# A change to a kernel

A Trainium2 kernel in raw Bass. Each change is traced through the code before it is run; then its result is given, and at the end why.

## The inputs

From the reference program:

~~~python
kernel_name = 'mk_xattn_seq_d2_seqx_r2_98df86'
~~~

The reference program's inputs, by name, type and shape:

~~~text
x: float32 [16, 256, 512]
ctx_1024: float32 [16, 256, 512]
mask_BxSxS2_bk0: bool [16, 256, 256]
L0_xattn_qn_w: float32 [512]
L0_xattn_qn_b: float32 [512]
L0_xattn_cn_w: float32 [512]
L0_xattn_cn_b: float32 [512]
L0_xattn_n2_w: float32 [512]
L0_xattn_n2_b: float32 [512]
L0_xattn_q_w: float32 [512, 512]
L0_xattn_kv_w: float32 [512, 1024]
L0_xattn_proj_w: float32 [512, 512]
L0_xattn_proj_b: float32 [512]
L0_xattn_fc1_w: float32 [512, 2048]
L0_xattn_fc1_b: float32 [2048]
L0_xattn_fc2_w: float32 [2048, 512]
L0_xattn_fc2_b: float32 [512]
L1_xattn_Wq1: float32 [16, 512, 32]
L1_xattn_Wk1: float32 [16, 512, 32]
L1_xattn_Wv1: float32 [16, 512, 32]
L1_xattn_Wq2: float32 [16, 512, 32]
L1_xattn_Wk2: float32 [16, 512, 32]
L1_xattn_Wv2: float32 [16, 512, 32]
L1_xattn_ln1_g: float32 [512]
L1_xattn_ln1_b: float32 [512]
L1_xattn_ln2_g: float32 [512]
L1_xattn_ln2_b: float32 [512]
L1_xattn_ln3_g: float32 [512]
L1_xattn_ln3_b: float32 [512]
L1_xattn_fc1_w: float32 [512, 512]
L1_xattn_fc1_b: float32 [512]
L1_xattn_fc2_w: float32 [512, 512]
L1_xattn_fc2_b: float32 [512]
~~~

## The kernel

This version passes the check below. Parts that the changes do not touch are left out, as marked.

~~~python
from contextlib import ExitStack
import numpy as np
import concourse.bass as bass
from concourse import mybir
F32 = mybir.dt.float32
F32R = mybir.dt.float32r
BF16 = mybir.dt.bfloat16
I32 = mybir.dt.int32
U8 = mybir.dt.uint8
ALU = mybir.AluOpType
ACT = mybir.ActivationFunctionType
AX_X = mybir.AxisListType.X
P = 128
B, S, C = 16, 256, 512
# ... lines 15 to 17 left out
HC = P // DH
TT = S // P
HID = 4 * C
# ... lines 21 to 50 left out
class Signals(dict):
# ... lines 52 to 57 left out
    def close(self):
        self.nc.clear_and_free_semaphores(list(self.values()))
# ... lines 60 to 68 left out
def attention_phase(nc, kind, x_src, ctx_src, mask_src, dst, mats, vecs, keep):
    masked_ctx, causal, cross = kind == "mask", kind == "causal", kind == "cross"
# ... lines 71 to 74 left out
    with ExitStack() as ctx:
        def sb(name, shape, dt=F32):
            return ctx.enter_context(nc.sbuf_tensor(f"{kind}_{name}", shape, dt))
        def bank(name, dt=F32):
# ... lines 79 to 111 left out
        else:
# ... lines 113 to 125 left out
            n_norms = 2 if cross else 1
            minus_mean = [sb(f"minus_mean{i}", [P, TT]) for i in range(n_norms)]
            rstd = [sb(f"rstd{i}", [P, TT]) for i in range(n_norms)]
            g_rep = sb("g_rep", [P, C])
            b_rep = sb("b_rep", [P, C])
            stats = sb("stats", [P, TT, 6])
            mv = sb("mv", [P, TT, 2])
            half = sb("half", [P, TT])
        if causal:
            tri = sb("tri", [P, 3 * P])
        if cross:
            x2T = [sb(f"x2T_{part}", [P, KC, S], F32R) for part in ("hi", "lo")]
            h32 = sb("h32", [P, KC, S])
            hT = [sb(f"hT_{part}", [P, KC, S], F32R) for part in ("hi", "lo")]
            gb_col = sb("gb_col", [P, 2, KC])
            f1b = sb("f1b", [P, KC])
            f1c = sb("f1c", [P, KC])
            f2b = sb("f2b", [P, C])
            g3 = sb("g3", [P, C])
            b3 = sb("b3", [P, C])
            m0 = sb("m0", [P, TT])
        SC = [bank(f"scores{i}") for i in range(HC)]
        PT = bank("probsT")
        O = bank("attended")
        W0, W1 = bank("work0"), bank("work1")
        HALF = C // 2
        T_BANK = (W1, O) if causal else (SC[2], SC[3], SC[2], SC[3])
        QK_BANK = W1 if cross else W0
        V_BANK = W0 if cross else W1
        POST_BANK = (W1, O) if cross else (SC[2], O)
        PT_BANK = (SC[0], SC[1], PT, PT)
        STAGES = (probT[:, 0:4, :], probT[:, 4:8, :], prob[:].rearrange("p u t s -> p u (t s)"), stage[:],
                  probT[:, 0:4, :])
        Oz = O[:, S:2 * S].rearrange("p (t h d) -> p t h d", t=TT, h=HC)
        s = Signals(nc, kind)
        ctx.callback(s.close)
        def where_vecs():
            if masked_ctx:
                return [(wcol[:, i, :], v) for i, v in enumerate(vecs[0:4])] + [
                    (p_bias[:], vecs[4].partition_broadcast(P))]
            out = [(g_rep[:], vecs[0].partition_broadcast(P)), (b_rep[:], vecs[1].partition_broadcast(P))]
            if cross:
                out += [(f1b[:], vecs[2]), (f2b[:], vecs[3].partition_broadcast(P)),
                        (g3[:], vecs[4].partition_broadcast(P)), (b3[:], vecs[5].partition_broadcast(P))]
            return out
        NV = len(where_vecs()) + (2 if cross else 0)
        WIDTH = (P, S) if causal else (S, S)
        FROM = (0, P) if causal else (0, S)
        block = ctx.enter_context(nc.Block())
        @block.sync
        def _(sp):
            def load_rows(b, first=False):
                if not first:
                    hold(sp, s["t_ps"], NP * b, s)
                    if lengths:
                        hold(sp, s["x_seen"], b, s)
# ... lines 182 to 208 left out
            if cross:
# ... lines 210 to 213 left out
            def turn(b, prev=True, nxt=True, after=True, late=True):
# ... lines 215 to 222 left out
                if cross and late:
# ... lines 224 to 226 left out
                if not cross and prev:
# ... lines 228 to 237 left out
            if cross:
# ... lines 239 to 241 left out
        def _(pool):
# ... lines 243 to 288 left out
            def query0(b, c):
# ... lines 290 to 292 left out
                hold(pool, s["qk_lo"], n, s)
# ... lines 294 to 310 left out
            def last_norm(b):
# ... lines 312 to 315 left out
                for t in range(TT):
                    ins = pool.tensor_scalar(y[:, t], (y if cross else res)[:, t], minus_mean[i][:, t:t + 1],
# ... lines 318 to 322 left out
            def last_gain(b):
                gain, shift = (g3, b3) if cross else (g_rep, b_rep)
# ... lines 325 to 369 left out
            if cross:
# ... lines 371 to 373 left out
            if cross:
# ... lines 375 to 382 left out
        def _(act):
            def matrix_hi(i):
                act.wait_ge(s[f"stage_loaded{i}"], IT)
                for k in range(KC):
                    act.activation(W[0][:, i, k], STAGES[i][:, k], ACT.Copy, scale=-SCALE if i == 0 else 1.0
                                   ).then_inc(s["w_hi_done"], 1)
# ... lines 389 to 411 left out
            def values(b, h):
                act.wait_ge(s["v_ps"], 2 * b + h + 1)
                if not isinstance(b, int) or b > 0:
                    act.wait_ge(s["av_done"], KC * b - (0 if h else 2))
                act.activation(V[:, :, h * H // 2:(h + 1) * H // 2, :],
                               V_BANK[:].rearrange("p (t h d) -> p t h d", t=TT, d=DH), ACT.Copy
                               ).then_inc(s["v_ready"], 1)
            def exps(b, u):
                act.wait_ge(s["masked"], UNITS * b + u + 1)
                c, h = u // HC, u % HC
                for qt in range(TT):
                    w = WIDTH[qt]
                    ins = act.activation(prob[:, u % 4, qt, 0:w], SC[h][:, FROM[qt]:FROM[qt] + w], ACT.Exp,
                                         bias=low[:, u % 4, qt:qt + 1], scale=-1.0,
                                         accum_out=sums[:, c, qt, h:h + 1])
                ins.then_inc(s["exp_done"], 1)
            def copy(b, u):
                c = u // HC
                act.wait_ge(s["pt_ready"], UNITS * b + u + 1)
                if u % HC == 0 and (c >= 2 or not isinstance(b, int) or b > 0):
                    act.wait_ge(s["av_done"], KC * b + c - 1)
                n = sum(WIDTH)
                act.activation(probT[:, u % 8, 0:n], PT_BANK[u % HC][:, 0:n], ACT.Copy).then_inc(s["copied"], 1)
            def attended(b, c):
                n = KC * b + c + 1
                act.wait_ge(s["av_done"], n)
                if lengths:
                    act.wait_ge(s["nan_done"], n)
                    ins = act.activation(OT[:], O[:, 0:S], ACT.Identity, bias=nan0[:, c % KC:c % KC + 1])
                else:
                    ins = act.activation(OT[:], O[:, 0:S], ACT.Copy)
                ins.then_inc(s["ot_done"], 1)
            def post_hi(b, p):
                act.wait_ge(s["post_ps"], 2 * (b - 1) + p + 1)
                if cross:
                    for i in range(2):
                        ch = 2 * p + i
                        ins = act.activation(x2T[0][:, ch, :], POST_BANK[p][:, i * S:(i + 1) * S], ACT.Identity,
                                             scale=gb_col[:, 0, ch:ch + 1])
                else:
                    ins = act.activation(zT[0][:, 2 * p:2 * p + 2, :],
                                         POST_BANK[p][:].rearrange("p (c t) -> p c t", c=2), ACT.Copy)
                ins.then_inc(s["post_hi"], 1)
            def relu(b, p):
                act.wait_ge(s["f1_ps"], 2 * (b - 1) + p + 1)
                act.wait_ge(s["bias_done"], 1)
                for i in range(2):
                    m = 2 * p + i
                    ins = act.activation(h32[:, m, :], (W0 if p else W1)[:, i * S:(i + 1) * S], ACT.Relu,
                                         bias=f1c[:, m:m + 1])
# ... lines 462 to 501 stand in the diff
                    turned(b + 1, 3)
# ... lines 503 to 523 stand in the diff
                if prev:
                    copy(b, -1)
                if cur:
                    for u in (0, 1, 2):
                        exps(b, u)
                if prev:
                    attended(b, -1)
                if cur:
                    exps(b, 3)
                    copy(b, 0)
                    copy(b, 1)
                    qk(b, 2)
                    copy(b, 2)
                    copy(b, 3)
                    for u in (4, 5, 6):
                        exps(b, u)
                    attended(b, 0)
                    exps(b, 7)
                    values(b, 1)
                    copy(b, 4)
                    copy(b, 5)
                    qk(b, 3)
                if nxt:
# ... lines 547 to 551 left out
                if cur:
                    copy(b, 7)
                    for u in (8, 9, 10):
                        exps(b, u)
                    attended(b, 1)
                    exps(b, 11)
# ... lines 558 to 563 left out
                if cur:
                    copy(b, 11)
                    exps(b, 12)
                    exps(b, 13)
                if nxt:
                    values(b + 1, 0)
                if cur:
                    exps(b, 14)
                    attended(b, 2)
                    exps(b, 15)
# ... lines 574 to 579 left out
            def cross_turn(b, prev, cur, nxt):
                if prev:
                    copy(b, -1)
                if cur:
                    for u in (0, 1, 2):
                        exps(b, u)
                if prev:
                    attended(b, -1)
                if cur:
                    exps(b, 3)
# ... lines 590 to 592 left out
                    values(b, 0)
                    copy(b, 2)
                    copy(b, 3)
                    for u in (4, 5, 6):
                        exps(b, u)
                    attended(b, 0)
                    exps(b, 7)
# ... lines 600 to 605 left out
                if cur:
                    copy(b, 6)
                    copy(b, 7)
                    exps(b, 8)
# ... lines 610 to 612 left out
                if cur:
                    for u in (9, 10, 11):
                        exps(b, u)
                    values(b, 1)
# ... lines 617 to 622 left out
                if cur:
                    copy(b, 9)
                    attended(b, 1)
                if prev:
                    relu(b, 1)
                if cur:
                    copy(b, 10)
                    copy(b, 11)
                    for u in (12, 13, 14):
                        exps(b, u)
                    attended(b, 2)
                    exps(b, 15)
                if nxt:
                    qk(b + 1, 0)
                if cur:
                    copy(b, 12)
                    copy(b, 13)
                if nxt:
                    qk(b + 1, 1)
                if cur:
                    copy(b, 14)
            turn = {"mask": mask_turn, "causal": causal_turn, "cross": cross_turn}[kind]
            if masked_ctx:
                matrix_hi(0)
                act.wait_ge(s["vec_loaded"], IT * NV)
                turned(0, 0)
                turned(0, 1)
                matrix_hi(1)
                turned(0, 2)
                turned(0, 3)
# ... lines 653 to 659 stand in the diff
                turned(0, 1)
                for i in range(NM):
                    matrix_hi(i)
                qk(0, 0)
                values(0, 0)
                qk(0, 1)
            if cross:
                turned(0, 0)
                turned(0, 1)
                matrix_hi(0)
                turned(0, 2)
                turned(0, 3)
                matrix_hi(1)
                qk(0, 0)
                matrix_hi(2)
                qk(0, 1)
                matrix_hi(3)
                matrix_hi(4)
                act.wait_ge(s["vec_loaded"], IT * NV)
            turn(0, False, True, True)
            with act.Fori(1, B - 1) as b:
                turn(b, True, True, True)
            turn(B - 1, True, True, False)
            turn(B, True, False, False)
        @block.vector
        def _(dve):
            head = {"mask": 7, "causal": 15, "cross": 14}[kind]
            per = {"mask": 6, "causal": 18, "cross": 23}[kind]
# ... lines 688 to 692 left out
            def matrix_lo(i):
                for k in range(KC):
                    dve.wait_ge(s["w_hi_done"], KC * i + k + 1)
                    dve.scalar_tensor_tensor(out=W[1][:, i, k], in0=STAGES[i][:, k], scalar=-SCALE if i == 0 else 1.0,
                                             in1=W[0][:, i, k].bitcast(F32), op0=ALU.mult, op1=ALU.subtract
                                             ).then_inc(s["w_lo_done"], 1)
# ... lines 699 to 730 left out
            def qk_lo(b, c):
                r = c % 2
                G = QK_BANK
                dve.wait_ge(s["qk_hi"], KC * b + c + 1)
                dve.tensor_tensor(QK[:, r, 0:4:3, :], G[:].rearrange("p (a s) -> p a s", a=2),
                                  QK[:, r, 1:3, :].bitcast(F32), ALU.subtract).then_inc(s["qk_lo"], 1)
# ... lines 737 to 753 left out
            def minima(b, c, heads=range(HC)):
                for h in heads:
                    masks_and_minima(b, HC * c + h)
            def masks_and_minima(b, u):
# ... lines 758 to 760 left out
                if h == 0 and not cross:
                    hold(dve, s["s_ready"], KC * b + c + 1, s)
                if cross:
                    dve.wait_ge(s["s_ready"], KC * b + c + 1)
                    ins = dve.tensor_reduce(low[:, u % 4, :], SC[h][:].rearrange("p (t k) -> p t k", t=TT), AX_X,
                                            ALU.min)
                else:
                    for qt in range(TT):
                        at = slice(FROM[qt], FROM[qt] + WIDTH[qt])
                        extra = tri[:, at] if causal else mask[:, qt, :]
                        ins = dve.tensor_tensor_reduce(SC[h][:, at], SC[h][:, at], extra, 1.0, F32_MAX, ALU.add,
                                                       ALU.min, low[:, u % 4, qt:qt + 1])
                ins.then_inc(s["masked"], 1)
            def attended(b, c):
                dve.wait_ge(s["z_ps"], KC * b + c + 1)
                c = c % KC
                chain.done(dve.reciprocal(rs[:], sums[:, c]))
                chain.wait()
                if lengths:
                    chain.done(dve.tensor_tensor(rs[:], rs[:], m_cur[:].unsqueeze(2).to_broadcast([P, TT, HC]), ALU.mult))
                    chain.wait()
                dve.tensor_tensor(z[:, :, c * P:(c + 1) * P].rearrange("p t (h d) -> p t h d", h=HC),
                                  Oz, rs[:].unsqueeze(3).to_broadcast([P, TT, HC, DH]), ALU.mult
                                  ).then_inc(s["z_done"], 1)
# ... lines 785 to 812 left out
            def post_lo(b, p):
                dve.wait_ge(s["post_hi"], 2 * (b - 1) + p + 1)
                if cross:
                    for i in range(2):
                        ch = 2 * p + i
                        ins = dve.scalar_tensor_tensor(out=x2T[1][:, ch, :], in0=POST_BANK[p][:, i * S:(i + 1) * S],
# ... lines 819 to 821 left out
                else:
                    ins = dve.tensor_tensor(zT[1][:, 2 * p:2 * p + 2, :],
                                            POST_BANK[p][:].rearrange("p (c t) -> p c t", c=2),
                                            zT[0][:, 2 * p:2 * p + 2, :].bitcast(F32), ALU.subtract)
                ins.then_inc(s["post_lo"], 1)
            def project(b, t):
# ... lines 828 to 830 left out
                dve.tensor_tensor(res[:, t], W1[:], res[:, t], ALU.add).then_inc(s["proj_read"], 1)
# ... lines 832 to 836 left out
                dve.wait_ge(s["f1_act"], 2 * (b - 1) + p + 1)
                dve.tensor_copy(hT[0][:, sl, :], h32[:, sl, :]).then_inc(s["f1_hi"], 1)
                dve.wait_ge(s["f1_hi"], 2 * (b - 1) + p + 1)
                dve.tensor_tensor(hT[1][:, sl, :], h32[:, sl, :], hT[0][:, sl, :].bitcast(F32), ALU.subtract
                                  ).then_inc(s["f1_lo"], 1)
            def fed(b, t):
                if t == 0:
                    dve.wait_ge(s["stored"], IT * (b - 1) + 1)
                    dve.wait_ge(s["res_shifted"], b)
                dve.wait_ge(s["proj_ps"], TT * (b - 1) + t + 1)
                dve.tensor_tensor(y[:, t], W0[:], f2b[:], ALU.add).then_inc(s["proj_read"], 1)
                dve.wait_ge(s["proj_read"], TT * (b - 1) + t + 2)
                chain.done(dve.scalar_tensor_tensor(out=y[:, t], in0=y[:, t], scalar=m0[:, t:t + 1],
                                                    in1=res[:, t], op0=ALU.mult, op1=ALU.add))
                chain.wait()
                chain.done(dve.bn_stats(stats[:, t, :], y[:, t]))
                if t == TT - 1:
                    chain.hold(s)
                    dve.sem_inc(s["res_free"], 1)
            def rows_kept(b):
                chain.done(dve.tensor_copy(m_cur[:], m_next[:]))
                if causal:
                    chain.done(dve.tensor_copy(keep[:, bass.ds(b * TT, TT)], m_next[:]))
# ... lines 860 to 907 stand in the diff
                    cuts(b, 1)
                if prev:
                    attended(b, -1)
                if cur:
                    rows_kept(b)
                    qk_lo(b, 2)
                if prev:
                    add_z(b)
                if cur:
                    minima(b, 1)
                if prev:
                    row_stats()
                    ln_var(b, 0)
                if cur:
                    cuts(b, 2)
                    attended(b, 0)
                    qk_lo(b, 3)
                if nxt:
                    turned(b + 1, 0)
                    turned(b + 1, 1)
                if cur:
                    minima(b, 2)
                    cuts(b, 3)
                    attended(b, 1)
                if nxt:
                    qk_lo(b + 1, 0)
                if cur:
                    minima(b, 3)
# ... lines 936 to 939 left out
                if cur:
                    attended(b, 2)
                if nxt:
                    qk_lo(b + 1, 1)
            def cross_turn(b, prev, cur, nxt):
                if cur:
                    minima(b, 0)
                if nxt:
                    front(b + 1)
                if cur:
                    cuts(b, 1)
                    qk_lo(b, 2)
                if prev:
                    attended(b, -1)
# ... lines 954 to 959 left out
                if cur:
                    minima(b, 1)
# ... lines 962 to 964 left out
                if cur:
                    qk_lo(b, 3)
# ... lines 967 to 972 left out
                if cur:
                    attended(b, 0)
                if cur:
                    minima(b, 2, (0, 1, 2))
                if prev:
                    post_lo(b, 0)
                    post_lo(b, 1)
                    chain.done(dve.tensor_copy(m0[:], keep[:, bass.ds((b - 1) * TT, TT)]))
                    chain.wait()
                if cur:
                    minima(b, 2, (3,))
# ... lines 984 to 989 left out
                if cur:
                    attended(b, 1)
# ... lines 992 to 995 left out
                if cur:
                    minima(b, 3)
                if nxt:
                    qk_lo(b + 1, 0)
                if prev:
                    fed(b, 0)
                if cur:
                    attended(b, 2)
                if nxt:
                    cuts(b + 1, 0)
                if prev:
                    fed(b, 1)
                    ln_var(b, 1)
                if nxt:
                    qk_lo(b + 1, 1)
            def turn(b, prev=True, cur=True, nxt=True):
                if prev and cur:
                    chain.turn(b)
                {"mask": mask_turn, "causal": causal_turn, "cross": cross_turn}[kind](b, prev, cur, nxt)
            dve.sem_inc(s["z_done"], 1)
            dve.sem_inc(s["proj_read"], 1)
            front(0)
            if masked_ctx:
                matrix_lo(0)
                turned(0, 0)
                turned(0, 1)
                matrix_lo(1)
                turned(0, 2)
                turned(0, 3)
# ... lines 1025 to 1031 stand in the diff
                turned(0, 1)
                for i in range(NM):
                    matrix_lo(i)
                dve.wait_ge(s["pool_setup"], 4)
                qk_lo(0, 0)
                cuts(0, 0)
                qk_lo(0, 1)
            if cross:
                rows_seen()
                turned(0, 0)
                turned(0, 1)
                matrix_lo(0)
                turned(0, 2)
                turned(0, 3)
                matrix_lo(1)
                dve.wait_ge(s["pool_setup"], 2)
                qk_lo(0, 0)
                cuts(0, 0)
                matrix_lo(2)
                qk_lo(0, 1)
                matrix_lo(3)
                matrix_lo(4)
            dve.wait_ge(s["vec_loaded"], IT * NV)
# ... lines 1055 to 1060 left out
        def _(pe):
            pe.wait_ge(s["pool_setup"], 1)
            def turn_over(b, k):
                src = x_in if k < 2 else c_in
                if k % 2 == 0:
                    if masked_ctx:
                        pe.wait_ge(s["x_ready"], 4 * b + k + 2)
                    elif k == 0:
                        pe.wait_ge(s["x_loaded"], IT * (b + 1))
                    else:
                        pe.wait_ge(s["c_masked"], TT * (b + 1))
                for i in range(2):
                    ch = 2 * (k % 2) + i
                    for t in range(TT):
                        ins = pe.transpose(T_BANK[k][:, i * S + t * P:i * S + (t + 1) * P],
                                           src[:, t, ch * P:(ch + 1) * P], ident[:])
                ins.then_inc(s["t_ps"], 1)
            def values(b, h, half):
                t = half
                ins = product(pe, V_BANK[:, t * HALF:(t + 1) * HALF],
                              lambda k, a: cT[a][:, k, t * P:(t + 1) * P],
                              lambda k, c: W[c][:, 2, k, h * HALF:(h + 1) * HALF])
                if half:
                    ins.then_inc(s["v_ps"], 1)
# ... lines 1085 to 1087 left out
            def keys(b, c, half=None):
                ins = product(pe, QK_BANK[:, S:2 * S], lambda k, a: W[a][:, 1, k, c * P:(c + 1) * P],
                              lambda k, p: cT[p][:, k, :], half)
                if half != 0:
                    ins.then_inc(s["qk_ps"], 1)
            def energies0(b, c):
                n = KC * b + c + 1
                pe.wait_ge(s["e0_in"], n)
                if c > 0:
                    turned_free(b, c - 1)
                elif not isinstance(b, int) or b > 0:
                    turned_free(b - 1, KC - 1)
# ... lines 1100 to 1104 left out
            def scores(b, c):
                n = KC * b + c + 1
                r = c % 2
                pe.wait_ge(s["qk_lo"], n)
# ... lines 1109 to 1113 left out
                for qt in range(TT):
                    at = slice(FROM[qt], FROM[qt] + WIDTH[qt])
                    for m, (a, p) in enumerate(PASSES):
                        for h in range(HC):
                            own = slice(h * DH, (h + 1) * DH)
                            ins = pe.matmul(SC[h][:, at], QK[own, r, 1 - a, qt * P:(qt + 1) * P],
                                            QK[own, r, 2 + p, 0:WIDTH[qt]], start=(m == 0),
                                            stop=(masked_ctx and m == 2))
                    if lengths:
                        for h in range(HC):
                            own = slice(h * DH, (h + 1) * DH)
                            ins = pe.matmul(SC[h][:, at], ones[own, :], cut[own, r, 0:WIDTH[qt]],
                                            start=False, stop=True)
                ins.then_inc(s["s_ready"], 1)
            def turn_probs(b, u):
                n = UNITS * b + u + 1
                h = u % HC
                pe.wait_ge(s["exp_done"], n)
                if h == 3:
                    pe.wait_ge(s["copied"], n - 1)
                at = 0
                for kt in range(TT):
                    for qt in range(TT):
                        if kt * P < WIDTH[qt]:
                            ins = pe.transpose(PT_BANK[h][:, at:at + P], prob[:, u % 4, qt, kt * P:(kt + 1) * P],
                                               ident[:])
                            at += P
                ins.then_inc(s["pt_ready"], 1)
            def turned_free(b, c):
                if c > 0 or not isinstance(b, int) or b > 0:
                    pe.wait_ge(s["copied"], UNITS * b + HC * c)
            def attend(b, c):
                pe.wait_ge(s["copied"], UNITS * b + HC * (c + 1))
                if c in (0, 2):
                    pe.wait_ge(s["v_ready"], 2 * b + 1 + c // 2)
                pe.wait_ge(s["z_done"], KC * b + c + 1)
                for kt in range(TT):
                    q0 = P if causal and kt else 0
                    for h in range(HC):
                        ins = pe.matmul(O[h * DH:(h + 1) * DH, q0:S], V[:, kt, HC * (c % KC) + h, :],
                                        probT[:, (HC * c + h) % 8, kt * S:kt * S + S - q0],
                                        start=(kt == 0), stop=(kt == 1))
                ins.then_inc(s["av_done"], 1)
            def attended(b, c):
                pe.wait_ge(s["ot_done"], KC * b + c + 1)
                for qt in range(TT):
                    ins = pe.transpose(O[:, S + qt * P:S + (qt + 1) * P], OT[:, qt * P:(qt + 1) * P], ident[:])
                ins.then_inc(s["z_ps"], 1)
            def post_turn(b, p):
                src = z if masked_ctx else res
                for i in range(2):
                    for t in range(TT):
                        ch = 2 * p + i
                        ins = pe.transpose(POST_BANK[p][:, i * S + t * P:i * S + (t + 1) * P],
                                           src[:, t, ch * P:(ch + 1) * P], ident[:])
                ins.then_inc(s["post_ps"], 1)
            def project(b, t, half):
                ins = product(pe, W1[:], lambda k, a: zT[a][:, k, t * P:(t + 1) * P], lambda k, p: W[p][:, 3, k, :],
# ... lines 1172 to 1174 left out
            def feed1(b, p):
                for i in range(2):
                    m = 2 * p + i
                    ins = product(pe, (W0 if p else W1)[:, i * S:(i + 1) * S],
# ... lines 1179 to 1181 left out
                product(pe, W0[:], lambda k, a: hT[a][:, k, t * P:(t + 1) * P],
                        lambda k, p: W[p][:, 4, k, :]).then_inc(s["proj_ps"], 1)
            def shift_through():
                pe.wait_ge(s["stage_loaded3"], IT)
                pe.wait_ge(s["vec_loaded"], IT * NV)
                for m in range(KC):
                    for k in range(KC):
                        ins = pe.matmul(W0[:, m:m + 1], stage[:, k, m * P:(m + 1) * P], gb_col[:, 1, k:k + 1],
                                        start=(k == 0), stop=(k == KC - 1))
                ins.then_inc(s["bias_ps"], 1)
            def first_product(out, i, lhs, rhs, t_lo):
                for k in range(KC):
                    pe.wait_ge(s["w_lo_done"], KC * i + k + 1)
                    if k % 2 == 0:
                        pe.wait_ge(s["t_lo"], t_lo + k // 2 + 1)
                    for n, (a, c) in enumerate(PASSES):
                        ins = pe.matmul(out, lhs(k, a), rhs(k, c), start=(k == 0 and n == 0),
                                        stop=(k == KC - 1 and n == len(PASSES) - 1))
                return ins
            def scores_taken(b, u):
                pe.wait_ge(s["exp_done"], UNITS * b + u + 1)
            def mask_turn(b, prev, cur, nxt):
                if cur:
# ... lines 1205 to 1253 stand in the diff
                    turn_over(b + 1, 0)
# ... lines 1255 to 1302 stand in the diff
                    else:
# ... lines 1304 to 1334 stand in the diff
                if prev:
                    turn_probs(b, -1)
                if cur:
                    pe.wait_ge(s["v_ready"], 2 * b + 1)
                    values(b, 1, 0)
                if prev:
                    attend(b, -1)
                if cur:
                    pe.wait_ge(s["qk_lo"], KC * b + 2)
                    queries(b, 2)
                    turn_probs(b, 0)
                if cur:
                    energies0(b, 1)
                    keys(b, 2, 0)
                    turn_probs(b, 1)
                if prev:
                    attended(b, -1)
                if cur:
                    keys(b, 2, 1)
                    pe.wait_ge(s["len_ready"], KC * b + 2)
                    turn_probs(b, 2)
                if cur:
                    scores(b, 1)
                    turn_probs(b, 3)
                    values(b, 1, 1)
                if cur:
                    attend(b, 0)
                    pe.wait_ge(s["qk_lo"], KC * b + 3)
                    queries(b, 3)
                    turn_probs(b, 4)
                if cur:
                    energies0(b, 2)
                    keys(b, 3, 0)
                    turn_probs(b, 5)
                    attended(b, 0)
                if cur:
                    keys(b, 3, 1)
                if nxt:
                    pe.wait_ge(s["v_ready"], 2 * b + 2)
                    turn_over(b + 1, 0)
# ... lines 1375 to 1377 left out
                if nxt:
                    pe.wait_ge(s["z_done"], KC * b + 2)
                    turn_over(b + 1, 1)
# ... lines 1381 to 1383 left out
                if nxt:
                    pe.wait_ge(s["t_lo"], NP * (b + 1) + 1)
                    pe.wait_ge(s["qk_lo"], KC * (b + 1))
# ... lines 1387 to 1391 left out
                if cur:
                    attend(b, 1)
# ... lines 1394 to 1397 left out
                if nxt:
                    keys(b + 1, 0, 0)
                if cur:
                    turn_probs(b, 9)
                    attended(b, 1)
                if nxt:
                    keys(b + 1, 0, 1)
# ... lines 1405 to 1407 left out
                if nxt:
                    values(b + 1, 0, 0)
# ... lines 1410 to 1412 left out
                if nxt:
                    values(b + 1, 0, 1)
                if cur:
                    attend(b, 2)
                if nxt:
                    pe.wait_ge(s["qk_lo"], KC * (b + 1) + 1)
# ... lines 1419 to 1421 left out
                if nxt:
                    energies0(b + 1, 0)
                    keys(b + 1, 1, 0)
                if cur:
                    turn_probs(b, 13)
                    attended(b, 2)
                if nxt:
                    keys(b + 1, 1, 1)
                    pe.wait_ge(s["len_ready"], KC * (b + 1) + 1)
                elif cur:
                    turned_free(b, 3)
                if cur:
                    turn_probs(b, 14)
            def cross_turn(b, prev, cur, nxt):
# ... lines 1436 to 1439 left out
                if cur:
                    pe.wait_ge(s["qk_lo"], KC * b + 2)
                    queries(b, 2)
                if prev:
                    attend(b, -1)
                if cur:
                    keys(b, 2)
                    turn_probs(b, 0)
                if cur:
# ... lines 1449 to 1451 left out
                    values(b, 0, 0)
                    turn_probs(b, 1)
                if prev:
                    attended(b, -1)
                if cur:
                    values(b, 0, 1)
                    pe.wait_ge(s["len_ready"], KC * b + 2)
                    turn_probs(b, 2)
                if cur:
                    scores(b, 1)
                    turn_probs(b, 3)
                    pe.wait_ge(s["qk_lo"], KC * b + 3)
                    queries(b, 3)
                if cur:
                    attend(b, 0)
                    keys(b, 3)
# ... lines 1468 to 1471 left out
                if nxt:
                    scores_taken(b, 6)
                    turn_over(b + 1, 0)
                    scores_taken(b, 7)
                    turn_over(b + 1, 1)
                if cur:
                    attended(b, 0)
                if cur:
                    pe.wait_ge(s["v_ready"], 2 * b + 1)
                    values(b, 1, 0)
# ... lines 1482 to 1488 left out
                if prev:
                    pe.wait_ge(s["res_done"], b)
                    if cur:
                        pe.wait_ge(s["qk_lo"], KC * (b + 1))
# ... lines 1493 to 1497 left out
                if cur:
                    energies0(b, 3)
                    values(b, 1, 1)
                    turn_probs(b, 8)
                if prev:
                    pe.wait_ge(s["post_lo"], 2 * b)
                    feed1(b, 0)
                if nxt:
                    scores_taken(b, 10)
                    turn_over(b + 1, 2)
                    scores_taken(b, 11)
                    turn_over(b + 1, 3)
                if cur:
                    turn_probs(b, 9)
                if cur:
                    attend(b, 1)
# ... lines 1514 to 1522 left out
                if cur:
                    attended(b, 1)
# ... lines 1525 to 1531 left out
                if nxt:
                    if prev:
                        pe.wait_ge(s["f1_act"], 2 * (b - 1) + 1)
                    else:
                        pe.wait_ge(s["qk_lo"], KC * (b + 1))
                    queries(b + 1, 0)
                if cur:
                    attend(b, 2)
                if nxt:
                    keys(b + 1, 0)
# ... lines 1542 to 1548 left out
                if cur:
                    attended(b, 2)
                    turn_probs(b, 13)
                if nxt:
                    energies0(b + 1, 0)
                    pe.wait_ge(s["qk_lo"], KC * (b + 1) + 1)
# ... lines 1555 to 1558 left out
                if nxt:
                    keys(b + 1, 1)
                    pe.wait_ge(s["len_ready"], KC * (b + 1) + 1)
                elif cur:
                    turned_free(b, 3)
                if cur:
                    turn_probs(b, 14)
            turn = {"mask": mask_turn, "causal": causal_turn, "cross": cross_turn}[kind]
            for k in range(NP):
                if k >= 2:
                    pe.wait_ge(s["t_act" if masked_ctx else "t_lo"], k - 1)
                turn_over(0, k)
# ... lines 1571 to 1573 left out
            if not cross:
                pe.wait_ge(s["w_lo_done"], 3 * KC)
                values(0, 0, 0)
                values(0, 0, 1)
# ... lines 1578 to 1580 left out
            pe.wait_ge(s["qk_lo"], 1)
            queries(0, 1)
            keys(0, 1)
# ... lines 1584 to 1590 left out
def mlp_phase(nc, x_src, dst, w1, w2, n_w, n_b, b1, b2):
# ... lines 1592 to 1597 left out
    with ExitStack() as ctx:
# ... lines 1599 to 1602 left out
        W1 = [sb(f"w1_{part}", [P, KC, HID], F32R) for part in ("hi", "lo")]
# ... lines 1604 to 1629 left out
        def part_of(w, i):
            n = i // 2
            return W2[w][:, 4 * n:4 * n + 4, :] if i % 2 else W1[w][:, :, 512 * n:512 * (n + 1)]
# ... lines 1633 to 1678 left out
        def _(act):
            def matrix_hi(i):
                act.wait_ge(s[f"stage_loaded{i % 2}"], IT * (i // 2 + 1))
                for k in range(4):
                    ins = act.activation(part_of(0, i)[:, k, :], stage[:, i % 2, k, :], ACT.Copy)
                ins.then_inc(s["w_hi"], 1)
# ... lines 1685 to 1693 left out
            matrix_hi(0)
# ... lines 1695 to 1697 left out
            matrix_hi(1)
            for m in range(MH):
                gelu(0, m)
                if m < 6:
                    matrix_hi(m + 2)
# ... lines 1703 to 1712 left out
        def _(dve):
# ... lines 1714 to 1730 left out
            def matrix_lo(i):
                dve.wait_ge(s["w_hi"], i + 1)
                for k in range(4):
                    ins = dve.tensor_tensor(part_of(1, i)[:, k, :], stage[:, i % 2, k, :],
                                            part_of(0, i)[:, k, :].bitcast(F32), ALU.subtract)
                ins.then_inc(s["w_lo"], 1)
# ... lines 1737 to 1759 left out
            matrix_lo(0)
            for k in range(KC):
                turned(0, k)
            matrix_lo(1)
            def turn(b, first=False):
                for m in range(MH):
                    split(b, m)
                    if first and m < 6:
                        matrix_lo(m + 2)
# ... lines 1769 to 1782 left out
        def _(pe):
            pe.wait_ge(s["pool_setup"], 1)
            def turn_over(b, k, first=False):
                if k == 0:
                    pe.wait_ge(s["xn_ready"], NT * (b + 1))
                if k >= 2:
                    pe.wait_ge(s["t_act"], KC * b + k - 1)
                elif first is False:
                    pe.wait_ge(s["t_act"], KC * b)
                for t in range(NT):
                    ins = pe.transpose(TB[k % 2][:, t * P:(t + 1) * P], xn[:, t, k * P:(k + 1) * P], ident[:])
                ins.then_inc(s["t_ps"], 1)
            def hidden(b, m, first=False):
                if first and m % 4 == 0:
                    pe.wait_ge(s["w_lo"], m // 2 + 1)
                for k in range(KC):
                    if m == 0:
                        pe.wait_ge(s["t_lo"], KC * b + k + 1)
                    for n, (a, p) in enumerate(PASSES):
                        ins = pe.matmul(F1[m % 2][:], W1[a][:, k, m * P:(m + 1) * P], xT[p][:, k, :],
                                        start=(k == 0 and n == 0), stop=(k == KC - 1 and n == 2))
                ins.then_inc(s["f1_ps"], 1)
            def down(b, m, first=False):
# ... lines 1806 to 1808 left out
                for t in range(NT):
# ... lines 1810 to 1816 left out
                    elif t == NT - 1:
                        ins.then_inc(s["f2_step"], 1)
            def turn(b, first=False, last=False):
# ... lines 1820 to 1823 left out
                if not last:
                    turn_over(b + 1, 0)
                    turn_over(b + 1, 1)
                down(b, MH - 2)
                if not last:
                    turn_over(b + 1, 2)
                    turn_over(b + 1, 3)
# ... lines 1831 to 1833 left out
            for k in range(KC):
                turn_over(0, k, first=True)
# ... lines 1836 to 1840 left out
def two_layers(nc, a, out):
# ... lines 1842 to 1845 left out
    with nc.sbuf_tensor("rows_that_count", [P, B * TT], F32) as keep:
# ... lines 1847 to 1855 left out
        attention_phase(nc, "cross", x3, a["ctx_1024"], None, out,
# ... lines 1857 to 1886 left out
~~~

## The check

Each version is built for the chip and then run in the instruction-level simulator with its race detector on. The run must end, and the outputs must be finite and agree with the reference within bounds. A version can fail by a data race, a semaphore race, a deadlock, NaN or inf, wrong values, a read of memory that it has not written, or a refusal by the build. The simulator fills memory that was never written with NaN and refuses most reads of bytes that still belong to an earlier tile.

## Change 1, to the kernel above

~~~diff
--- before.py
+++ after.py
@@ -462,40 +462,36 @@
                 ins.then_inc(s["f1_act"], 1)
             def mask_turn(b, prev, cur, nxt):
                 if prev:
-                    copy(b, -1)
-                if cur:
-                    for u in (0, 1, 2):
+                    attended(b, -1)
+                if cur:
+                    for u in (0, 1, 2, 3):
                         exps(b, u)
-                if prev:
-                    attended(b, -1)
-                if cur:
-                    exps(b, 3)
-                    values(b, 1)
                     copy(b, 0)
                     copy(b, 1)
+                    copy(b, 2)
+                    values(b, 1)
                 if prev:
                     post_hi(b, 1)
-                if cur:
-                    copy(b, 2)
+                elif cur:
+                    matrix_hi(3)
+                if cur:
+                    copy(b, 3)
                     qk(b, 2)
-                    copy(b, 3)
-                    for u in (4, 5, 6):
+                    attended(b, 0)
+                    for u in (4, 5, 6, 7):
                         exps(b, u)
-                    attended(b, 0)
-                    exps(b, 7)
                     copy(b, 4)
                     copy(b, 5)
+                    copy(b, 6)
                 if nxt:
                     turned(b + 1, 0)
                     turned(b + 1, 1)
                 if cur:
-                    copy(b, 6)
+                    copy(b, 7)
                     qk(b, 3)
-                    copy(b, 7)
-                    for u in (8, 9, 10):
+                    attended(b, 1)
+                    for u in (8, 9, 10, 11):
                         exps(b, u)
-                    attended(b, 1)
-                    exps(b, 11)
                     copy(b, 8)
                 if nxt:
                     turned(b + 1, 2)
@@ -503,21 +499,21 @@
                 if cur:
                     copy(b, 9)
                     copy(b, 10)
+                    copy(b, 11)
                 if nxt:
                     qk(b + 1, 0)
                 if cur:
-                    copy(b, 11)
-                    for u in (12, 13, 14):
+                    attended(b, 2)
+                    for u in (12, 13, 14, 15):
                         exps(b, u)
-                    attended(b, 2)
-                    exps(b, 15)
-                if nxt:
-                    values(b + 1, 0)
-                if cur:
                     copy(b, 12)
                     copy(b, 13)
+                    copy(b, 14)
+                if nxt:
+                    values(b + 1, 0)
+                if cur:
                     post_hi(b + 1, 0)
-                    copy(b, 14)
+                    copy(b, 15)
                 if nxt:
                     qk(b + 1, 1)
             def causal_turn(b, prev, cur, nxt):
@@ -653,7 +649,6 @@
                 matrix_hi(2)
                 qk(0, 0)
                 values(0, 0)
-                matrix_hi(3)
                 qk(0, 1)
             if causal:
                 turned(0, 0)
@@ -860,48 +855,45 @@
                 chain.hold(s)
             def mask_turn(b, prev, cur, nxt):
                 if cur:
-                    minima(b, 0, (0, 1))
-                    qk_lo(b, 1)
-                    minima(b, 0, (2, 3))
+                    minima(b, 0)
                 if prev:
                     attended(b, -1)
                 if nxt:
                     front(b + 1)
                 if prev:
                     post_lo(b, 1)
-                if cur:
-                    minima(b, 1, (0, 1))
+                elif cur:
+                    matrix_lo(3)
+                if cur:
                     qk_lo(b, 2)
-                    minima(b, 1, (2, 3))
+                if cur:
+                    minima(b, 1)
+                    attended(b, 0)
                 if prev:
                     project(b, 0)
-                if cur:
-                    attended(b, 0)
                 if nxt:
                     turned(b + 1, 0)
                     turned(b + 1, 1)
                 if cur:
-                    minima(b, 2, (0, 1))
                     qk_lo(b, 3)
-                    minima(b, 2, (2, 3))
+                if cur:
+                    minima(b, 2)
+                    attended(b, 1)
                 if prev:
                     project(b, 1)
                 if nxt:
                     turned(b + 1, 2)
                     turned(b + 1, 3)
-                if cur:
-                    attended(b, 1)
-                if cur:
-                    minima(b, 3, (0, 1))
-                if nxt:
                     qk_lo(b + 1, 0)
                 if cur:
-                    minima(b, 3, (2, 3))
+                    minima(b, 3)
+                    attended(b, 2)
                 if nxt:
                     mask_floats(b + 1)
                 if cur:
-                    attended(b, 2)
                     post_lo(b + 1, 0)
+                if nxt:
+                    qk_lo(b + 1, 1)
             def causal_turn(b, prev, cur, nxt):
                 if cur:
                     minima(b, 0)
@@ -1025,7 +1017,7 @@
                 matrix_lo(2)
                 qk_lo(0, 0)
                 mask_floats(0)
-                matrix_lo(3)
+                qk_lo(0, 1)
             if causal:
                 rows_seen()
                 turned(0, 0)
@@ -1205,49 +1197,41 @@
                     if prev:
                         pe.wait_ge(s["post_lo"], 2 * (b - 1) + 1)
                     scores(b, 0)
-                if prev:
-                    turn_probs(b, -1)
-                if cur:
                     pe.wait_ge(s["v_ready"], 2 * b + 1)
                     values(b, 1, 0)
                 if prev:
-                    attend(b, -1)
-                if cur:
+                    attended(b, -1)
+                if cur:
+                    turn_probs(b, 0)
                     values(b, 1, 1)
-                    turn_probs(b, 0)
-                if prev:
-                    attended(b, -1)
-                if cur:
+                    turn_probs(b, 1)
                     pe.wait_ge(s["qk_lo"], KC * b + 2)
                     queries(b, 2, 0)
-                    turn_probs(b, 1)
+                    turn_probs(b, 2)
                     queries(b, 2, 1)
                 if prev:
                     pe.wait_ge(s["z_done"], KC * b + 1)
                     post_turn(b - 1, 1)
                 if cur:
-                    keys(b, 2, 0)
-                    turned_free(b, 0)
-                    turn_probs(b, 2)
-                    keys(b, 2, 1)
+                    turn_probs(b, 3)
+                    keys(b, 2)
+                    attend(b, 0)
                 if cur:
                     scores(b, 1)
-                    turn_probs(b, 3)
                 if prev:
                     pe.wait_ge(s["post_lo"], 2 * b)
                     pe.wait_ge(s["v_ready"], 2 * b + 2 if cur else 2 * B)
                     project(b, 0, 0)
                 if cur:
-                    attend(b, 0)
+                    attended(b, 0)
+                    turn_probs(b, 4)
                 if prev:
                     project(b, 0, 1)
                 if cur:
-                    turn_probs(b, 4)
-                if cur:
-                    attended(b, 0)
+                    turn_probs(b, 5)
                     pe.wait_ge(s["qk_lo"], KC * b + 3)
                     queries(b, 3, 0)
-                    turn_probs(b, 5)
+                    turn_probs(b, 6)
                     queries(b, 3, 1)
                 if nxt:
                     scores_taken(b, 6)
@@ -1255,48 +1239,45 @@
                     scores_taken(b, 7)
                     turn_over(b + 1, 1)
                 if cur:
-                    keys(b, 3, 0)
-                    turned_free(b, 1)
-                    turn_probs(b, 6)
-                    keys(b, 3, 1)
+                    turn_probs(b, 7)
+                    keys(b, 3)
+                    attend(b, 1)
                 if cur:
                     if nxt:
                         pe.wait_ge(s["t_act"], NP * (b + 1) + 2)
                     scores(b, 2)
-                    turn_probs(b, 7)
                 if prev:
                     pe.wait_ge(s["proj_read"], TT * (b - 1) + 2)
                     project(b, 1, 0)
                 if cur:
-                    attend(b, 1)
+                    attended(b, 1)
+                    turn_probs(b, 8)
                 if prev:
                     project(b, 1, 1)
                 if cur:
-                    turn_probs(b, 8)
+                    turn_probs(b, 9)
                 if nxt:
                     scores_taken(b, 10)
                     turn_over(b + 1, 2)
+                    scores_taken(b, 11)
+                    turn_over(b + 1, 3)
+                if cur:
+                    turn_probs(b, 10)
+                if nxt:
                     pe.wait_ge(s["qk_lo"], KC * (b + 1))
                     pe.wait_ge(s["t_lo"], NP * (b + 1) + 2)
                     queries(b + 1, 0)
-                    scores_taken(b, 11)
-                    turn_over(b + 1, 3)
-                if cur:
-                    turn_probs(b, 9)
-                if cur:
-                    attended(b, 1)
+                if cur:
+                    turn_probs(b, 11)
                 if nxt:
                     pe.wait_ge(s["t_lo"], NP * (b + 1) + 3)
                     keys(b + 1, 0, 0)
-                if cur:
-                    turned_free(b, 2)
-                    turn_probs(b, 10)
-                if nxt:
                     pe.wait_ge(s["t_lo"], NP * (b + 2))
                     keys(b + 1, 0, 1)
                 if cur:
+                    attend(b, 2)
+                if cur:
                     scores(b, 3)
-                    turn_probs(b, 11)
                 if nxt:
                     if prev:
                         pe.wait_ge(s["proj_read"], TT * b + 1)
@@ -1304,31 +1285,28 @@
                         pe.wait_ge(s["v_ready"], 2 * b + 2)
                     values(b + 1, 0, 0)
                 if cur:
-                    attend(b, 2)
+                    attended(b, 2)
+                    turn_probs(b, 12)
                 if nxt:
                     values(b + 1, 0, 1)
                 if cur:
-                    turn_probs(b, 12)
-                if cur:
-                    attended(b, 2)
+                    turn_probs(b, 13)
                 if nxt:
                     pe.wait_ge(s["qk_lo"], KC * (b + 1) + 1)
                     queries(b + 1, 1, 0)
                 if cur:
-                    turn_probs(b, 13)
+                    turn_probs(b, 14)
                 if nxt:
                     queries(b + 1, 1, 1)
                 if cur:
                     pe.wait_ge(s["z_done"], KC * b + 3)
                     scores_taken(b, 14)
                     post_turn(b, 0)
-                if nxt:
-                    keys(b + 1, 1, 0)
-                if cur:
-                    turned_free(b, 3)
-                    turn_probs(b, 14)
-                if nxt:
-                    keys(b + 1, 1, 1)
+                    turn_probs(b, 15)
+                if nxt:
+                    keys(b + 1, 1)
+                if cur:
+                    attend(b, 3)
             def causal_turn(b, prev, cur, nxt):
                 if cur:
                     scores(b, 0)
~~~

### Trace

1. The diff, hunk by hunk.
 - ACT `mask_turn`, first hunk: `copy(b, -1)` goes; `exps` run in groups of four; `values(b, 1)` follows `copy(b, 2)`; `post_hi(b, 1)` precedes `copy(b, 3)`; `matrix_hi(3)` runs in turn 0. Touches `prob`, `probT`, `OT`, V, SC, PT, O, `stage`.
 - ACT, second hunk: copies 11 to 15 move, with `copy(b, 15)` inside its own turn.
 - ACT prologue: `matrix_hi(3)` goes.
 - DVE `mask_turn`: `minima` are no longer split, `qk_lo(b, 1)` moves to the turn before, `matrix_lo(3)` enters turn 0, `attended` and `project` swap. Touches `low`, `QK`, `z`, `zT`, O and W1.
 - DVE prologue: `qk_lo(0, 1)` replaces `matrix_lo(3)`.
 - PE, three hunks: each `attend(b, c)` moves before `scores(b, c + 1)`, `attend(b, 3)` ends its own turn, all mask `turned_free` calls go, and `turn_probs` shift one place. Touches `copied`, `z_done`, `post_lo`, and banks SC, PT, O.

2. Bank map for kind "mask". `T_BANK` is SC[2], SC[3], SC[2], SC[3]. `QK_BANK` is W0 and `V_BANK` is W1. `POST_BANK = (SC[2], O)`. `PT_BANK = (SC[0], SC[1], PT, PT)`. The attended products write `O[.., 0:S]`, the transposes back write `O[:, S:2S]`, and `post_turn(.., 1)` writes all 512 columns of O.

3. ACT, `prob` slots. Does `exps(b, 4)` overwrite slot 0 before PE has transposed it? `copy(b, 0)` earlier on ACT waits `pt_ready` at 16b+1, which is that transpose. Slots 1 to 3 follow by copies 1 to 3, all before `exps(b, 4)`. For `exps(b+1, 0)`, `copy(b, 15)` now lies in the earlier turn. Closed.

4. PT without `turned_free`. Unit 4c+2 overwrites PT, last read by the copy of unit 4c-1. For c = 1, `turn_probs(b, 6)` follows `attend(b, 0)`, whose `pe.wait_ge(s["copied"], UNITS * b + HC * (c + 1))` is 16b+4. For c = 0 in turn b+1, `attend(b, 3)` waits 16b+16. Units with h = 3 keep their own wait. The removed waits are covered.

5. SC[0] and SC[1] hold transposed probabilities when `scores(b, 1)` overwrites them. `attend(b, 0)` just before has waited for `copied` 16b+4, and `turn_probs(b, 3)` has waited for `exp_done` 16b+4. The same holds for c = 2 with 16b+8. Closed by those lines.

6. `probT` and V. `copy(b, 0)` waits `av_done` 4b-1. Slots 0 to 3 were last used by `attend(b-1, 2)`, the (4b-1)th, so that suffices. `copy(b, 4)` overwrites slots 4 to 7, whose reader `attend(b-1, 3)` gives 4b; ACT `attended(b, -1)` already waited for 4b. `values(b, 1)` waits for 4b too. Closed.

7. Matrix 3 in turn 0. ACT `matrix_hi(3)` follows `values(0, 1)`, which needs `v_ps` 2; PE issues that product after `turn_probs(0, 0)`. DVE `matrix_lo(3)` waits `w_hi_done` up to 16. First use is `project` in turn 1, after PE waits `post_lo` 2, incremented by DVE later than `matrix_lo(3)`. That `post_lo` also orders PE after the ACT half, since `matrix_lo` waited on it. Closed.

8. Deadlock, middle turn. ACT copies 0 to 2 need PE units 0 to 2. `values(b, 1)` needs `values(b, 1, 1)`, issued between units 0 and 1. `post_hi(b, 1)` needs `post_turn(b - 1, 1)`, before unit 3. PE unit 3 needs `copied` 16b+3, from `copy(b, 2)`. PE `attend(b, 0)` needs `copy(b, 3)`, after `post_hi`, with no dependence back on PE. DVE reaches `post_lo(b, 1)` after `attended(b, -1)`, whose `z_ps` PE issues early. `keys(b, 2)` precedes the ACT `qk(b, 2)` demand. No cycle in the printed lines. At the end, turn B has only `prev`; `attend(B-1, 3)` ran in turn B-1, so `attended(B, -1)` can proceed.

9. O bank, the new place of `attend(b, 0)`. Sequence on PE in turn b ≥ 1: wait `z_done` 4b+1, `post_turn(b - 1, 1)` fills all of O, `turn_probs(b, 3)`, `keys(b, 2)`, `attend(b, 0)` writes `O[h * DH:(h + 1) * DH, q0:S]`. The readers of the post-turn data are ACT `post_hi(b, 1)` and DVE `post_lo(b, 1)`, which reads `POST_BANK[p][:]`, that is all of O. Is each finished before `attend(b, 0)`?
 ACT: `post_hi(b, 1)` precedes `copy(b, 3)`, and `attend` waits `copied` 16b+4. ACT is a strict FIFO, so that reader is covered.

10. DVE reader. In turn 1, `post_lo(1, 1)` raises `post_lo` to 2. PE waits before `attend(1, 0)`: `post_lo` 1 (before `scores(1, 0)`), `v_ready` 3, `ot_done` 4, `exp_done` 20, `qk_lo` 6, `z_done` 5, `copied` 20. `z_done` starts at 1 by `dve.sem_inc`, so 5 is DVE `attended(1, -1)`, issued before `front(2)` and `post_lo(1, 1)`. `qk_lo` 6 is `qk_lo(1, 1)`, now issued in turn 0. `exp_done` 20 needs only `minima(1, 0)`, also earlier. `copied` 20 needs ACT `copy(1, 3)`, which waits only `pt_ready`, and ACT waits nothing from `post_lo`.
 The wait that does cover it, `pe.wait_ge(s["post_lo"], 2 * b)`, stands after `scores(b, 1)`, hence after `attend(b, 0)`. Before the change, that wait and `project(b, 0, 0)` preceded `attend(b, 0)`.

11. Could an unseen line supply the edge? `queries` is issued before `post_turn(b - 1, 1)` completes its pair with DVE, and `keys` is printed with no wait of its own. `scores(b, 1)` has hidden lines but runs after `attend(b, 0)`, and `scores(b, 0)` runs before `post_turn(b - 1, 1)`. The printed waits of `attend` itself are whole: `copied`, `v_ready` for c = 0 and c = 2, `z_done`. So the PE write of `O[:, 0:S]` and the DVE read of the same columns are unordered. The Trainium skill's page "PSUM — Partial Sum Buffer" also makes a TensorE write and a VectorE read of one bank and quadrant at once a collision error, so even disjoint columns would not excuse it.

12. Remaining places. `attend(b, 3)` waits `z_done` 4b+4, which is DVE `attended(b, 2)`; Oz is free. `post_turn(b, 0)` into SC[2] waits `scores_taken(b, 14)`, and `scores(b+1, 0)` waits `post_lo` 2b+1. W1: `project(b, 0, 0)` waits `v_ready` 2b+2, after which ACT has drained it. QK slot 1 for `qk_lo(b+1, 1)` follows `minima(b, 3)`, which waited for `scores(b, 3)`. These close.

13. Weighing. Order, slots and bank reuse close except for one: from turn 1 on, `attend(b, 0)` overwrites O with no wait for DVE `post_lo(b, 1)`. The missing edge exists on every schedule, while corrupted z residuals would depend on timing. The forecast is a data race reported on the O bank.

Verdict before the run: it fails with a data race (chance of passing: 6 in 100).

### Result

The version failed with a data race.

~~~text
PsumBankConflict: PSUM bank conflict (core 0): PE WRITE(mask_attended) and the earlier DVE READ(mask_attended) both use PSUM bank 5, partitions 0-31, and nothing orders them: the earlier instruction is DVE instruction #160 and engine PE is only synchronized with DVE instructions through #149.
Prior Instruction I-938 : DVE TensorTensor wait:S[mask_post_hi]>=R[DVE_tmp_935] out=[dt.float32r@mask_zT_lo_set+512:[[1024, 128], [1, 512]]] in=[dt.float32@mask_attended_set:[[512, 128], [1, 512]], dt.float32@mask_zT_hi_set+512:[[1024, 128], [1, 512]]] op=AluOpType.subtract  update:S[mask_post_lo]++1
Current Instruction I-1811 :  PE Matmult wait:S[mask_z_done]>=R[PE_tmp_1682] out=[dt.float32@mask_attended_set:[[512, 32], [1, 256]]] in=[dt.float32@mask_probT_set:[[4096, 128], [1, 256]], dt.float32@mask_v_set:[[1024, 128], [1, 32]]] start_tensor_calc=True stop_tensor_calc=False tile_size=(128, 32) tile_position=(0, 0) 
~~~

## Trying a fix

Steps 9 to 11 found this fault. The earlier access, I-938, is DVE instruction #160, `post_lo(b, 1)` reading all of O (bank 5). I-1811 is `attend(b, 0)`, whose PE knows DVE only through #149. A repair must put `post_lo` 2b before that `attend`; turn B still needs the later wait.

~~~diff
--- before.py
+++ after.py
@@ -1216,4 +1216,6 @@
                     turn_probs(b, 3)
                     keys(b, 2)
+                    if prev:
+                        pe.wait_ge(s["post_lo"], 2 * b)
                     attend(b, 0)
                 if cur:
~~~

The new wait reaches `post_lo(b, 1)`, which follows `post_hi(b, 1)`, so both readers of O finish before `attend(b, 0)` writes. DVE needs for it only PE work issued earlier, `post_turn(b - 1, 1)` included, and nothing from `scores(b, 1)`, unless left-out lines of `front` or the pool need it. Turn 0 skips the wait. A cycle there, or a second race hidden by the first, is the remaining risk; the other printed orders close, so passing is likely. Chance of passing: 83 in 100.

The patched version passed the check.

The passing run confirms that the added wait removes the reported race and brings no deadlock; the patched version was not run on a chip. The patch cures the fault. "A repair must put `post_lo` 2b before that `attend`" is too strong: a wait there on a count that DVE raises after `post_lo(b, 1)`, such as `qk_lo` at 4b+3, would also order the read. Given up is the overlap of `attend(b, 0)` and `scores(b, 1)` with `post_lo(b, 1)`. The printed lines show no other place to mend.

## Why change 1 failed

The deciding rule is that a write into a PSUM bank has to be ordered after every earlier reader of that bank, in the same quadrant of 32 partitions, on another engine. It comes from the message and the code. Before the change, the wait on `post_lo` at `2 * b` and `project(b, 0, 0)` stood ahead of `attend(b, 0)`. The Trainium skill's PSUM page adds wrong data to the collision error, so on a chip the result could be wrong when the two accesses overlap in time.

The trace in hindsight. Steps 9 and 10 decided it, and both hold on their point: the ACT reader is covered through `copy(b, 3)`, and the DVE reader by none of the printed waits. Step 8 is false in "with no dependence back on PE": `copy(b, 3)` waits `pt_ready` 16b+4, a PE increment, met by the earlier `turn_probs(b, 3)`. Step 11 rests partly on the left-out bodies of `queries` and `product`; the message settles that no edge is hidden there. The pass of the patched version, which has one more wait, agrees with the deadlock reading of step 8 and the closings of step 12.

To carry over. When a write into a shared PSUM bank is moved ahead of other work on its engine, list every reader of the bank's previous contents on each other engine, and check that a wait already passed covers each one.
